# A change to a kernel

A Trainium2 kernel in raw Bass. Each change is traced through the code before it is run; then its result is given, and at the end why.

## The inputs

From the reference program:

~~~python
kernel_name = 'mk_adaln_d1_jaxref_r4_dd6f08'
~~~

The reference program's inputs, by name, type and shape:

~~~text
L0_attn_x: float32 [2, 2048, 256]
L0_attn_W: float32 [768, 256]
L0_attn_b: float32 [768]
L0_ffn_w_ln1: float32 [256]
L0_ffn_Wq: float32 [256, 1024]
L0_ffn_Wkva: float32 [256, 64]
L0_ffn_Wkvb: float32 [32, 512]
L0_ffn_Wo: float32 [1024, 256]
L0_ffn_w_ln2: float32 [256]
L0_ffn_Wgate: float32 [256, 8]
L0_ffn_expert_bias: float32 [8]
L0_ffn_Wg: float32 [8, 256, 128]
L0_ffn_Wu: float32 [8, 256, 128]
L0_ffn_Wd: float32 [8, 128, 256]
L0_ffn_sWg: float32 [1, 256, 128]
L0_ffn_sWu: float32 [1, 256, 128]
L0_ffn_sWd: float32 [1, 128, 256]
L0_c: float32 [2, 256]
L0_wmod: float32 [256, 1536]
~~~

## The kernel

This version passes the check below. Parts that the changes do not touch are left out, as marked.

~~~python
import numpy as np
import concourse.bass as bass
from concourse import mybir
from concourse.alu_op_type import AluOpType as ALU
from contextlib import ExitStack
FP32 = mybir.dt.float32
F32R = mybir.dt.float32r
BF16 = mybir.dt.bfloat16
ACT = mybir.ActivationFunctionType
AX = mybir.AxisListType
B, T, C = 2, 2048, 256
P = 128
KT = C // P
GT = 512
NTILE = GT // P
NGRP = T // GT
HEADS = 16
HG = 4
NG = B * HEADS // HG
HD1 = C // HEADS
HD2, ROPE, LAT = 64, 32, 32
E, I = 8, 128
# ... lines 23 to 29 left out
def modulation(nc, d, m):
    with ExitStack() as ctx:
        sb = lambda n, s, t=FP32: ctx.enter_context(nc.sbuf_tensor(n, s, t))
        sem = lambda n: nc.alloc_semaphore(n)
# ... lines 34 to 43 left out
        def _(sp):
# ... lines 45 to 51 left out
            sp.dma_start(m.ebias[:, :], d["ebias"].rearrange("(a n) -> a n", a=1).broadcast_to([P, E])).then_inc(loaded, 16)
# ... lines 53 to 94 left out
def product3(pe, out, hi, lo, x_hi, x_lo, first, last, **kw):
    pe.matmul(out, lo, x_hi, start=first, stop=False, **kw)
    pe.matmul(out, hi, x_lo, start=False, stop=False, **kw)
    return pe.matmul(out, hi, x_hi, start=False, stop=last, **kw)
def split_weights(nc, name, jobs):
    with ExitStack() as ctx:
        sem = lambda n: nc.alloc_semaphore(name + n)
# ... lines 102 to 105 left out
        def _(sp):
            for n, (loads, stage, hi, lo) in enumerate(jobs):
# ... lines 108 to 110 left out
        def _(act):
            for n, (loads, stage, hi, lo) in enumerate(jobs):
# ... lines 113 to 115 left out
        def _(dve):
            for n, (loads, stage, hi, lo) in enumerate(jobs):
                dve.wait_ge(high, n + 1)
                dve.tensor_tensor(lo, stage, hi, ALU.subtract)
def project1(nc, d, m):
    with ExitStack() as ctx:
        sb = lambda n, s, t=FP32: ctx.enter_context(nc.sbuf_tensor("p1_" + n, s, t))
        sem = lambda n: nc.alloc_semaphore("p1_" + n)
# ... lines 124 to 149 left out
        def _(sp):
            with sp.Fori(0, NGRP) as i:
                for b in range(B):
                    sp.wait_ge(u_ready[b], i)
                    sp.dma_start(x[:, b], x_v[b, bass.ds(i, 1)].rearrange("a p t c -> (a p) t c")).then_inc(x_loaded[b], 16)
                for b in range(B):
                    for n in range(4):
# ... lines 157 to 159 left out
                        for s, half in enumerate((qk_hi, qk_lo)):
                            sp.dma_start(d["qk1"][n // 2, s, row:row + P, bass.ds(i * GT, GT)],
                                         half[:, r, :].bitcast(FP32)).then_inc(qk_stored[r], 16)
                    sp.wait_ge(u_ready[b], i + 1)
                    sp.dma_start(u_v[b, bass.ds(i, 1)].rearrange("a p t c -> (a p) t c"), u[:, b]).then_inc(u_stored[b], 16)
            for b in range(B):
                sp.wait_ge(u_stored[b], 16 * NGRP)
                sp.wait_ge(qk_stored[b], 16 * 2 * 4 * NGRP)
        @block.gpsimd
        def _(pool):
            with pool.Fori(0, NGRP) as i:
# ... lines 171 to 178 left out
        def _(act):
            with act.Fori(0, NGRP) as i:
# ... lines 181 to 194 left out
        def _(dve):
            with dve.Fori(0, NGRP) as i:
# ... lines 197 to 222 left out
                for b in range(B):
# ... lines 224 to 231 left out
                    for half in range(2):
                        dve.wait_ge(v_psum[half], 2 * i + b + 1)
                        dst = m.v1[:, 4 * b:4 * b + 4, bass.ds(i * NTILE + 2 * half, 2), :].rearrange("p g t f -> p t g f")
                        dve.tensor_tensor(dst, pV[:, half].rearrange("p t (g f) -> p t g f", g=4),
# ... lines 236 to 238 left out
        def _(pe):
            with pe.Fori(0, NGRP) as i:
                for b in range(B):
# ... lines 242 to 255 left out
                    for half in range(2):
                        pe.wait_ge(v_read[half], 2 * i + b)
                        for t in range(2):
                            at = P * (2 * half + t)
                            for k in range(KT):
                                mm = product3(pe, pV[:, half, t, :], hT_hi[:, b, k, at:at + P], hT_lo[:, b, k, at:at + P],
# ... lines 262 to 265 left out
def attention(nc, d, m, second):
    with ExitStack() as ctx:
        name = "a2_" if second else "a1_"
        sb = lambda n, s, t=FP32: ctx.enter_context(nc.sbuf_tensor(name + n, s, t))
        sem = lambda n: nc.alloc_semaphore(name + n)
        KH = 1 if second else HG
        SCALE = HD2 ** -0.5 if second else 1.0
        NS, NR = 3, 3 if second else 4
        STACKS = 2 if second else 1
        q = [sb(f"q{n}", [P, NGRP, HG, GT], F32R) for n in range(STACKS)]
        kmax = sb("kmax", [P, KH, T], F32R)
        kmax_first = sb("kmax_first", [P, KH, GT], F32R)
        key = [sb(f"key{n}", [P, KH, T], F32R) for n in range(STACKS)]
        MAX_ROWS = P if second else 96
# ... lines 280 to 282 left out
        rowmax = sb("rowmax", [P, 2, HG, NTILE, NGRP])
        fullmax = sb("fullmax", [P, HG * NTILE])
        neg_hi, neg_lo = sb("neg_hi", [HG * NTILE, P], F32R), sb("neg_lo", [HG * NTILE, P], F32R)
        pR = ctx.enter_context(nc.psum_tensor(name + "pR", [P, NR, GT], FP32))
        pS = ctx.enter_context(nc.psum_tensor(name + "pS", [P, NS, GT], FP32))
        pO = ctx.enter_context(nc.psum_tensor(name + "pO", [P, GT], FP32))
        if second:
# ... lines 290 to 298 left out
        q_loaded, kmax_loaded, key_loaded = ([sem(f"{n}{c}") for c in range(NGRP)] for n in ("q_loaded", "kmax_loaded", "key_loaded"))
        first_loaded = [sem("first_loaded")]
# ... lines 301 to 303 left out
        s_psum, exp_ready, pv_done = sem("s_psum"), sem("exp_ready"), sem("pv_done")
        z_added, z_psum = sem("z_added"), sem("z_psum")
        o_copied, recip_ready, out_ready = sem("o_copied"), sem("recip_ready"), sem("out_ready")
        out_stored = [sem(f"out_stored{c}") for c in range(2)]
        block = ctx.enter_context(nc.Block())
        s_bank = lambda c, kt, h: (HG * (upto(c) + kt) + h) % NS
        def bank_before(c, kt, h):
            at = HG * (upto(c) + kt) + h
            return at - NS if at >= NS else max(n for n in range(HG * STEPS) if n % NS == at % NS) - HG * STEPS
        upto = lambda c: 2 * c * (c + 1)
        STEPS = upto(NGRP)
        FILLS = 4 if second else 7
        QL = 16 * (6 if second else 4)
# ... lines 317 to 323 stand in the diff
            return sum(pool_adds[:at]) if at >= 0 else -sum(pool_adds[at:])
        score_step = lambda g, c, kt: STEPS * g + upto(c) + kt
        first_query = lambda c, kt: max(0, P * (kt - 4 * c))
        def rows(c, tiles=range(NTILE)):
            return [("R", c, h, t, kc) for t in tiles for h in range(HG) for kc in range(c + 1)]
        def chain_up(*parts):
            side, late = [], []
            for part in parts:
                side += part[:3] + late + part[3:]
                c, h, t, kc = part[-1][1:]
                late = []
                if t == NTILE - 1:
# ... lines 336 to 389 stand in the diff
        def _(sp):
            def load_q(c, g):
                cols = slice(c * GT, (c + 1) * GT)
                if second:
                    for s in range(2):
                        for k in range(2):
                            v = d["q2"][bass.ds(g, 1), s, k, :, cols].rearrange("a (h r) t -> r (a h) t", h=HG)
                            at = 64 * s + 32 * k
                            sp.dma_start(q[0][at:at + 32, c].bitcast(FP32), v).then_inc(q_loaded[c], 16)
                            if s == 0:
                                sp.dma_start(q[1][at:at + 32, c].bitcast(FP32), v).then_inc(q_loaded[c], 16)
                else:
                    for n, s in enumerate((0, 0, 1, 1)):
                        v = d["qk1"][0, s, bass.ds(64 * g, 64), cols].rearrange("(h f) t -> f h t", h=HG)
                        sp.dma_start(q[0][16 * n:16 * n + 16, c].bitcast(FP32), v).then_inc(q_loaded[c], 16)
            def load_kmax(c, g, tile=kmax, signal=kmax_loaded):
                cols = slice(c * GT, (c + 1) * GT)
                if second:
                    sp.sem_inc(sp_passed, 1)
                    for n in range(2):
                        v = d["k2"][bass.ds(g // 4, 1), 0, :, cols].rearrange("a f t -> (a f) t")
                        sp.dma_start(tile[64 * n:64 * n + 64, 0, cols].bitcast(FP32), v).then_inc(signal[c], 16)
                else:
                    for n, s in enumerate((0, 1, 0, 1)):
                        v = d["qk1"][1, s, bass.ds(64 * g, 64), cols].rearrange("(h f) t -> f h t", h=HG)
                        sp.dma_start(tile[16 * n:16 * n + 16, :, cols].bitcast(FP32), v).then_inc(signal[c], 16)
            def load_k(c, g):
                cols = slice(c * GT, (c + 1) * GT)
                if second:
                    sp.sem_inc(sp_passed, 1)
                    for n, at, s in ((0, 0, 0), (0, 64, 0), (1, 0, 1)):
                        v = d["k2"][bass.ds(g // 4, 1), s, :, cols].rearrange("a f t -> (a f) t")
                        sp.dma_start(key[n][at:at + 64, 0, cols].bitcast(FP32), v).then_inc(key_loaded[c], 16)
                else:
                    for n, s in enumerate((0, 1, 0, 1)):
                        v = d["qk1"][1, s, bass.ds(64 * g, 64), cols].rearrange("(h f) t -> f h t", h=HG)
                        sp.dma_start(key[0][16 * n:16 * n + 16, :, cols].bitcast(FP32), v).then_inc(key_loaded[c], 16)
            def store_max(c, count):
                sp.wait_ge(neg_ready, count + 1)
                for row, half in ((96, neg_hi), (97, neg_lo)):
# ... lines 430 to 440 stand in the diff
            for c in range(3):
                load_q(c, 0)
                load_kmax(c, 0)
            load_kmax(3, 0)
            for c in range(NGRP):
# ... lines 446 to 486 stand in the diff
        def _(pool):
            fills = [(t[64:P].bitcast(FP32), 0.0) for t in ((q[1], key[1]) if second else (q[0], kmax, kmax_first, key[0]))]
            fills += [(ones[:, :], 1.0)] if second else [(val[:, :, :, 16:32], 0.0), (val[:, :, :, 16:17], 1.0)]
            fills += [(key[-1][96:98].bitcast(FP32), 1.0)]
            for n, (place, value) in enumerate(fills):
                if n:
                    pool.wait_ge(filled, n)
                pool.memset(place, value).then_inc(filled, 1)
            pool.wait_ge(filled, FILLS)
            def values(c, g):
                if second:
                    src = m.lat[:, bass.ds((g // 4) * (T // P) + 4 * c, 4), :]
                    pool.tensor_copy(val[:, 4 * c:4 * c + 4, 0, :], src).then_inc(val_ready, 1)
                else:
                    src = m.v1[:, bass.ds(g, 1), 4 * c:4 * c + 4, :].rearrange("p a t (h f) -> p (a t) h f", h=HG)
                    pool.tensor_copy(val[:, 4 * c:4 * c + 4, :, 0:16], src).then_inc(val_ready, 1)
            if second:
                pool.sem_inc(z_added, EXP_CREDIT)
            def work(items, g, r):
                for item in items:
                    if item[0] == "V" and second and by_pool(*item[1:]) and item[2] > 0:
                        _, c, kt = item
                        n = score_step(g, c, kt)
                        at = first_query(c, kt)
                        pool.wait_ge(exp_ready, EXP_CREDIT + HG * n + HG)
                        before = EXP_CREDIT + ADDS * g + adds_before(upto(c) + kt)
                        if kt == 1:
                            pool.wait_ge(z_psum, 4 * g + c)
                            pool.tensor_tensor(zsum[:, :, :], prob[:, 0, :, :], prob[:, 1, :, :], ALU.add).then_inc(z_added, 1)
# ... lines 516 to 522 stand in the diff
                values(c, 0)
            run(pool, work)
        @block.scalar
        def _(act):
            act.sem_inc(exp_ready, EXP_CREDIT)
            def work(items, g, r):
                for item in items:
                    if item[0] == "S":
                        _, c, kt, h = item
                        n = score_step(g, c, kt)
                        at = first_query(c, kt)
                        if h == 0:
                            act.wait_ge(pv_done, n + 1)
                            if second:
                                done = upto(c) + kt - (2 if c and kt == 4 else 3)
                                act.wait_ge(z_added, EXP_CREDIT + ADDS * g + adds_before(done))
                        act.wait_ge(s_psum, HG * n + h + 1)
                        act.activation(prob[:, kt % 4, h, at:GT], pS[:, s_bank(c, kt, h), at:GT], ACT.Exp, scale=SCALE).then_inc(exp_ready, 1)
                    if item[0] == "E":
                        c = item[1]
                        act.wait_ge(pv_done, PV_CREDIT + score_step(g, c, 4 * c + 4))
                        act.wait_ge(out_ready, 4 * g + c)
                        act.activation(oT[:, :], pO[:, :], ACT.Copy).then_inc(o_copied, 1)
            run(act, work)
        @block.vector
# ... lines 548 to 554 stand in the diff
                    if item[0] == "R":
                        _, c, h, t, kc = item
                        used += 1
                        dve.wait_ge(r_psum, r + 1)
                        if kc < c:
                            dve.tensor_reduce(rowmax[:, c % 2, h, t, kc:kc + 1], pR[:, bank, :], axis=AX.X, op=ALU.max).then_inc(r_read, 1)
                        else:
                            n = P * (t + 1)
                            dve.sem_inc(dve_passed, 1)
                            dve.tensor_tensor_reduce(out=pR[:, bank, 0:n], in0=pR[:, bank, 0:n], in1=m.causal[:, GT - n:GT],
                                                     scale=1.0, scalar=-3e38, op0=ALU.add, op1=ALU.max,
                                                     accum_out=rowmax[:, c % 2, h, t, kc:kc + 1]).then_inc(r_read, 1)
                    if item[0] == "K":
# ... lines 568 to 570 left out
                    if item[0] == "F":
                        c = item[1]
# ... lines 573 to 575 left out
                    if item[0] == "M":
                        used += 1
                        count = max_count(items, g, item[1])
# ... lines 579 to 586 left out
                    if item[0] == "O":
                        c = item[1]
# ... lines 589 to 599 left out
                    if item[0] == "N":
                        _, c, n = item
                        piece = slice(P * n, P * n + P)
                        if n == 0:
                            dve.wait_ge(z_psum, 4 * g + c + 1)
                            dve.wait_ge(o_copied, 4 * g + c + 1)
                            dve.wait_ge(out_stored[c % 2], 16 * (2 * g + c // 2))
                        dve.reciprocal(recip[:, piece], pZ[:, piece]).then_inc(recip_ready, 1)
                        dve.wait_ge(recip_ready, 4 * (4 * g + c) + n + 1)
                        ins = dve.tensor_tensor(out[:, c % 2, piece], oT[:, piece], recip[:, piece], ALU.mult)
                        if n == NTILE - 1:
                            ins.then_inc(out_ready, 1)
            run(dve, work)
        @block.tensor
        def _(pe):
# ... lines 615 to 621 stand in the diff
                    if item[0] == "R":
                        _, c, h, t, kc = item
                        used += 1
                        step = g if c == 3 else g + 1
                        if h == 0 and t == 0:
                            if kc == 0:
                                pe.wait_ge(q_loaded[c], QL * (step + 1))
                            pe.wait_ge((kmax_loaded if c else first_loaded)[kc], KML * (step + 1))
                        pe.wait_ge(r_read, r + 1)
                        n = GT if kc < c else P * (t + 1)
                        pe.matmul(pR[:, bank, 0:n], q[0][0:MAX_ROWS, c, h, P * t:P * t + P],
                                  (kmax if c else kmax_first)[0:MAX_ROWS, h % KH, GT * kc:GT * kc + n], start=True, stop=True).then_inc(r_psum, 1)
                    if item[0] == "M":
                        used += 1
                        pe.wait_ge(r_read, r + 1)
                        pe.wait_ge(fullmax_ready, max_count(items, g, item[1]) + 1)
                        pe.transpose(pR[0:HG * NTILE, bank, 0:P], fullmax[:, :], m.eye[:, :]).then_inc(r_psum, 1)
                    if item[0] == "S":
                        _, c, kt, h = item
                        n = score_step(g, c, kt)
                        at = first_query(c, kt)
# ... lines 643 to 648 left out
                        pe.wait_ge(exp_ready, EXP_CREDIT + HG * STEPS * g + bank_before(c, kt, h) + 1)
                        bank_s = s_bank(c, kt, h)
                        for s in range(STACKS):
                            mm = pe.matmul(pS[:, bank_s, at:GT], key[s][0:rows_exp[s], h % KH, P * kt:P * kt + P],
                                           q[s][0:rows_exp[s], c, h, at:GT], start=(s == 0), stop=(s == STACKS - 1 and not diagonal))
                        if diagonal:
                            mm = pe.matmul(pS[:, bank_s, at:at + P], m.after16[:, :], m.eye16[:, :], start=False, stop=True)
                        mm.then_inc(s_psum, 1)
                    if item[0] == "V":
                        _, c, kt = item
                        n = score_step(g, c, kt)
                        at = first_query(c, kt)
# ... lines 661 to 667 left out
                        for h in range(HG):
                            mm = pe.matmul(pO[32 * h:32 * h + 32, at:GT], val[:, kt, h % KH, :], prob[:, kt % 4, h, at:GT],
                                           start=(kt == 0), stop=ends)
                        if second and not by_pool(c, kt):
# ... lines 672 to 674 left out
                            for h in range(HG):
                                mm = pe.matmul(pZ[32 * h:32 * h + 32, at:GT], ones[:, :], prob[:, kt % 4, h, at:GT],
                                               start=begins, stop=(c == 0 and kt == 3))
                        mm.then_inc(pv_done, 1)
                    if item[0] == "Z":
                        c = item[1]
                        pe.wait_ge(z_added, EXP_CREDIT + ADDS * g + adds_before(upto(c + 1)))
                        if c == 0:
                            pe.wait_ge(pv_done, PV_CREDIT + score_step(g, 0, 4))
                            pe.sem_inc(z_psum, 1)
                            continue
# ... lines 686 to 688 left out
                    if item[0] == "O":
                        used += 1
                        pe.wait_ge(r_read, r + 1)
                        pe.wait_ge(o_copied, 4 * g + item[1] + 1)
# ... lines 693 to 695 left out
                    if item[0] == "K":
# ... lines 697 to 699 left out
            run(pe, work)
def project2(nc, d, m):
    with ExitStack() as ctx:
        sb = lambda n, s, t=FP32: ctx.enter_context(nc.sbuf_tensor("p2_" + n, s, t))
        sem = lambda n: nc.alloc_semaphore("p2_" + n)
        sems = lambda n: [sem(f"{n}{b}") for b in range(2)]
        G = HEADS // HG
# ... lines 707 to 755 left out
        def _(sp):
            with sp.Fori(0, NGRP) as i:
                for b in range(B):
                    sp.wait_ge(x1_ready[b], i)
                    sp.dma_start(u[:, b], tok("u1")[b, bass.ds(i, 1)].rearrange("a p t c -> (a p) t c")).then_inc(loaded[b], 16)
                    for g in range(G):
                        src = d["o1"][4 * b + g, bass.ds(i * GT, GT)].rearrange("(t p) f -> p t f", p=P)
                        sp.dma_start(o[:, b, :, 64 * g:64 * g + 64], src).then_inc(loaded[b], 16)
                for b in range(B):
                    sp.wait_ge(xin_ready[b], i + 1)
                    sp.dma_start(tok("xin")[b, bass.ds(i, 1)].rearrange("a p t c -> (a p) t c"), xin[:, b]).then_inc(stored[b], 16)
                    for g in range(G + 1):
                        cols = bass.ds(i * GT, GT)
                        if g < G:
                            sp.wait_ge(n_lo_ready[g % 2], n_use(i, b, g) + 1)
                            sp.sem_inc(sp_passed, 1)
                            for s, half in enumerate((n_hi, n_lo)):
                                sp.dma_start(d["q2"][4 * b + g, s, 0, :, cols], half[:, g % 2, :].bitcast(FP32)).then_inc(n_stored[g % 2], 16)
                        sp.wait_ge(r_lo_ready, r_piece(i, b, g) + 1)
                        r = r_ring(b, g)
                        for s, half in enumerate((r_hi, r_lo)):
                            dst, rows = (d["q2"][4 * b + g, s, 1, :, cols], P) if g < G else (d["k2"][b, s, :, cols], 64)
                            sp.dma_start(dst, half[0:rows, r, :].bitcast(FP32)).then_inc(r_stored[r], 16)
                    sp.dma_start(tok("x1")[b, bass.ds(i, 1)].rearrange("a p t c -> (a p) t c"), x1[:, b]).then_inc(stored[b], 16)
            for b in range(B):
                sp.wait_ge(stored[b], 32 * NGRP)
                sp.wait_ge(n_stored[b], 32 * 4 * NGRP)
                sp.wait_ge(r_stored[b], 32 * 5 * NGRP)
        @block.gpsimd
        def _(pool):
            with pool.Fori(0, NGRP) as i:
# ... lines 787 to 793 left out
        def _(act):
            with act.Fori(0, NGRP) as i:
# ... lines 796 to 804 left out
                for b in range(B):
# ... lines 806 to 809 left out
                    for g in range(G + 1):
# ... lines 811 to 814 left out
                        rows = P if g < G else 64
# ... lines 816 to 818 left out
                        act.activation(r_hi[0:rows, r, :], turned[0:rows, r, :], ACT.Copy).then_inc(r_hi_ready, 1)
        @block.vector
        def _(dve):
            with dve.Fori(0, NGRP) as i:
# ... lines 823 to 858 left out
                for b in range(B):
# ... lines 860 to 863 left out
                    for g in range(G + 1):
# ... lines 865 to 867 left out
                        rows = slice(0, P) if g < G else slice(32, 64)
                        piece = r_piece(i, b, g)
                        dve.wait_ge(r_psum, piece + 1)
                        cols = bass.ds(i * GT, GT)
                        dve.tensor_tensor(by_cos[rows, :], pR[rows, 0, :], cos[rows, cols], ALU.mult)
                        if g == G:
                            dve.tensor_copy(turned[0:32, r_ring(b, g), :], pR[0:32, 0, :])
                        dve.tensor_tensor(by_sin[rows, :], pR[rows, 1, :], sin[rows, cols], ALU.mult).then_inc(r_read, 1)
                        dve.wait_ge(r_read, piece + 1)
                        dve.tensor_tensor(turned[rows, r_ring(b, g), :], by_cos[rows, :], by_sin[rows, :], ALU.add).then_inc(turned_ready, 1)
                        rows = P if g < G else 64
                        dve.wait_ge(r_hi_ready, piece + 1)
                        dve.tensor_tensor(r_lo[0:rows, r_ring(b, g), :], turned[0:rows, r_ring(b, g), :], r_hi[0:rows, r_ring(b, g), :],
                                          ALU.subtract).then_inc(r_lo_ready, 1)
                    dve.wait_ge(l_psum, 2 * i + b + 1)
                    dve.tensor_copy(m.lat[:, bass.ds(i * NTILE + b * (T // P), NTILE), :], pL[:, :, :]).then_inc(l_read, 1)
        @block.tensor
        def _(pe):
            with pe.Fori(0, NGRP) as i:
                for b in range(B):
# ... lines 888 to 895 left out
                    for t in range(NTILE):
                        at = slice(P * t, P * t + P)
                        for k in range(KT):
                            mm = product3(pe, pL[:, t, :], xT_hi[:, b, k, at], xT_lo[:, b, k, at],
# ... lines 900 to 917 left out
def fold_weights(nc, name, d, kvb, loads, jobs):
    with ExitStack() as ctx:
        sem = lambda n: nc.alloc_semaphore(name + n)
# ... lines 921 to 927 left out
        def _(sp):
# ... lines 929 to 932 left out
            for dst, src in loads:
                sp.dma_start(dst, src).then_inc(loaded, 16)
        @block.tensor
        def _(pe):
            pe.wait_ge(loaded, 16 * (HG + len(loads)))
            for n, (left, right, hi, lo) in enumerate(jobs):
# ... lines 939 to 942 left out
        def _(act):
            for n, (left, right, hi, lo) in enumerate(jobs):
# ... lines 945 to 947 left out
        def _(dve):
            for n, (left, right, hi, lo) in enumerate(jobs):
                dve.wait_ge(high, n + 1)
                dve.tensor_tensor(lo, ps[:, n % 2, 0:right.shape[-1]], hi, ALU.subtract).then_inc(low, 1)
def experts(nc, d, m):
    with ExitStack() as ctx:
        sb = lambda n, s, t=FP32: ctx.enter_context(nc.sbuf_tensor("e_" + n, s, t))
        sem = lambda n: nc.alloc_semaphore("e_" + n)
        sems = lambda n: [sem(f"{n}{b}") for b in range(2)]
        G, EX = HEADS // HG, E + 1
# ... lines 958 to 961 left out
        gate_hi, gate_lo = sb("gate_hi", [P, KT, E], F32R), sb("gate_lo", [P, KT, E], F32R)
        sel_st = sb("sel_st", [64, E, P])
        sel = sb("sel", [64, E, P], F32R)
        rank = sb("rank", [P, E])
        with ExitStack() as inner:
            st = lambda n, s, t=FP32: inner.enter_context(nc.sbuf_tensor("e_" + n, s, t))
            wo, kvb = st("wo", [P, G, C]), st("kvb", [P, G, P])
            fold_weights(nc, "e_fold", d, kvb,
                         [(wo[32 * j:32 * j + 32, :, :], d["Wo"].rearrange("(g j n) c -> j n g c", j=HG, n=HD2)[j, 0:32])
                          for j in range(HG)] + [(sel_st[:, :, :], d["sel"].rearrange("k (e p) -> k e p", e=E)),
                                                 (rank[:, :], d["rank"].rearrange("(a n) -> a n", a=1).broadcast_to([P, E]))],
                         [(kvb[:, g, :], wo[:, g, :], wo_hi[:, g, :], wo_lo[:, g, :]) for g in range(G)])
        with ExitStack() as inner:
            st = lambda n, s, t=FP32: inner.enter_context(nc.sbuf_tensor("e_" + n, s, t))
            g_st, u_st, d_st, gate_st = (st("g_st", [P, KT, EX, I]), st("u_st", [P, KT, EX, I]), st("d_st", [P, EX, C]),
                                         st("gate_st", [P, KT, E]))
            up = lambda name: d[name].rearrange("e (k p) n -> p k e n", p=P)
            split_weights(nc, "e_w", [
                ([(up("Wg")[:, k], g_st[:, k, 0:E]) for k in range(KT)] + [(up("sWg")[:, k], g_st[:, k, E:EX]) for k in range(KT)],
                 g_st[:, :, :, :], wg_hi[:, :, :, :], wg_lo[:, :, :, :]),
                ([(up("Wu")[:, k], u_st[:, k, 0:E]) for k in range(KT)] + [(up("sWu")[:, k], u_st[:, k, E:EX]) for k in range(KT)],
                 u_st[:, :, :, :], wu_hi[:, :, :, :], wu_lo[:, :, :, :]),
                ([(d["Wd"].rearrange("e p n -> p e n"), d_st[:, 0:E, :]), (d["sWd"].rearrange("e p n -> p e n"), d_st[:, E:EX, :])],
# ... lines 985 to 994 left out
        logit, pick1, pick2 = sb("logit", [P, NTILE, E]), sb("pick1", [P, NTILE, E]), sb("pick2", [P, NTILE, E])
        top, best = sb("top", [P, 2, NTILE]), sb("best", [P, NTILE])
        gap, weight = sb("gap", [P, 2, NTILE]), sb("weight", [P, 2, NTILE])
        comb = sb("comb", [P, NTILE, E])
# ... lines 999 to 1020 left out
        FRONT = ("P", "A", "N", "R", "X", "L", "W", "C")
        def order(experts_too, front):
            after = {1: "P", 2: "A", 3: "NR", 4: "X", 5: "L", 6: "W", 7: "C"}
            if not experts_too:
                return [(s, 0) for s in FRONT]
            items = []
            for j in range(EX):
                items.append(("G", j))
                if j < E:
                    items.append(("B", j))
                if j:
                    items.append(("D", j - 1))
                if front:
                    items += [(s, 0) for s in after.get(j, "")]
            return items + [("D", E), ("Y", 0)]
        PAIRS = EX + 2
        def run(eng, work):
            work(order(False, True), -1, 1, 0, 0, 0, 0)
            with eng.Fori(0, NGRP - 1) as i:
                for b in range(B):
                    work(order(True, True), i, b, i + b, 1 - b, 2 + PAIRS * (2 * i + b), b)
            i = NGRP - 1
            work(order(True, True), i, 0, i, 1, 2 + PAIRS * 2 * i, 0)
# ... lines 1044 to 1046 left out
        def _(sp):
            def work(items, i, b, fi, fb, pair, parity):
                if ("P", 0) in items:
                    fn = 2 * fi + fb
                    sp.wait_ge(o_lo_ready, fn)
                    sp.dma_start(o_st[:, :, :], d["o2"][4 * fb:4 * fb + 4, :, bass.ds(fi * GT, GT)].rearrange("g p t -> p g t")).then_inc(o_loaded, 16)
                    if ("Y", 0) in items:
                        sp.wait_ge(y_ready, 2 * i + b)
                        sp.sem_inc(sp_passed, 1)
                    sp.dma_start(xin[:, fb], tok("xin", fb, fi)).then_inc(x_loaded[fb], 16)
                    sp.dma_start(x1[:, fb], tok("x1", fb, fi)).then_inc(x_loaded[fb], 16)
                if ("Y", 0) in items:
                    sp.wait_ge(y_ready, 2 * i + b + 1)
                    sp.sem_inc(sp_passed, 1)
                    sp.dma_start(tok("out", b, i), y[:, b]).then_inc(out_stored[b], 16)
            run(sp, work)
            for b in range(B):
                sp.wait_ge(out_stored[b], 16 * NGRP)
        @block.gpsimd
        def _(pool):
            pool.memset(combT[:, :, :].bitcast(FP32), 0.0).then_inc(filled, 1)
            pool.sem_inc(p_lo_ready, RING)
            def work(items, i, b, fi, fb, pair, parity):
                n, fn = 2 * i + b, 2 * fi + fb
                for step, j in items:
                    use, s = EX * n + j, (b + j) % 2
                    if step == "P":
                        pool.wait_ge(o_hi_ready, fn + 1)
                        pool.tensor_tensor(o_lo[:, :, :], o_st[:, :, :], o_hi[:, :, :], ALU.subtract).then_inc(o_lo_ready, 1)
                    if step == "B" or step == "G" and j == E:
                        pool.wait_ge(p_hi_ready, use + 1)
                        pool.wait_ge(down_done, use + 1)
                        pool.tensor_tensor(p_lo[:, s, :], prod[:, s, :], p_hi[:, s, :], ALU.subtract).then_inc(p_lo_ready, 1)
                    if step == "Y":
                        pool.wait_ge(y_sum, n + 1)
                        pool.tensor_tensor(y[:, b], y[:, b], m.mod[:, b, 5, :].unsqueeze(1).broadcast_to([P, NTILE, C]),
                                           ALU.mult).then_inc(y_scaled, 1)
                        pool.wait_ge(y_scaled, n + 1)
                        pool.tensor_tensor(y[:, b], y[:, b], x1[:, b], ALU.add).then_inc(y_ready, 1)
            run(pool, work)
        @block.scalar
        def _(act):
            act.activation(sel[:, :, :], sel_st[:, :, :], ACT.Copy).then_inc(sel_ready, 1)
            def work(items, i, b, fi, fb, pair, parity):
                n, fn = 2 * i + b, 2 * fi + fb
                used = 0
                for step, j in items:
                    use, s = EX * n + j, (b + j) % 2
                    if step == "P":
                        act.wait_ge(o_loaded, 16 * (fn + 1))
                        act.wait_ge(x2_ready, fn)
                        act.activation(o_hi[:, :, :], o_st[:, :, :], ACT.Copy).then_inc(o_hi_ready, 1)
                    if step == "N":
                        act.wait_ge(x2_ready, fn + 1)
                        for t in range(NTILE):
                            last = act.activation(squares[:, t, :], x2[:, fb, t, :], ACT.Square, accum_out=ssq[:, t:t + 1])
                        last.then_inc(ssq_ready, 1)
                    if step == "R":
                        act.wait_ge(ms_ready, fn + 1)
                        act.activation(rms[:, :], ssq[:, :], ACT.Sqrt).then_inc(rms_ready, 1)
                    if step == "X":
                        act.wait_ge(pair_psum, pair + used + 1)
                        for k in range(KT):
                            last = act.activation(xT_hi[:, fb, k, :], pPair[:, (parity + used) % 2, k, :], ACT.Copy, scale=m.wln[:, 1, k:k + 1])
                        last.then_inc(xT_hi_ready, 1)
                    if step == "W":
                        act.wait_ge(gap_ready, fn + 1)
                        act.activation(weight[:, :, :], gap[:, :, :], ACT.Sigmoid).then_inc(weight_ready, 1)
                    if step == "C":
                        act.wait_ge(g_psum, 2 * fn + 2)
                        act.activation(combT[0:E, fb, :], pG[0:E, :], ACT.Copy).then_inc(combT_hi_ready, 1)
                    if step == "G":
                        act.wait_ge(pair_psum, pair + used + 1)
                        act.wait_ge(prod_ready, use + 1)
                        act.activation(silu[:, s, :], pPair[:, (parity + used) % 2, 0, :], ACT.Silu).then_inc(silu_ready, 1)
                    if step == "B" or step == "G" and j == E:
                        act.wait_ge(prod_ready, RING + use + 1)
                        act.wait_ge(down_done, use + 1)
                        act.activation(p_hi[:, s, :], prod[:, s, :], ACT.Copy).then_inc(p_hi_ready, 1)
                    used += step in "GAX"
            run(act, work)
        @block.vector
        def _(dve):
# ... lines 1130 to 1134 left out
            def work(items, i, b, fi, fb, pair, parity):
# ... lines 1136 to 1138 left out
                for step, j in items:
# ... lines 1140 to 1165 left out
                    if step == "L":
# ... lines 1167 to 1173 left out
                        dve.tensor_tensor(logit[:, :, :], pG[:, 0:NTILE * E].rearrange("p (t e) -> p t e", e=E),
                                          m.ebias[:, :].unsqueeze(1).broadcast_to([P, NTILE, E]), ALU.add).then_inc(g_read, 1)
# ... lines 1176 to 1196 left out
                    if step == "C":
                        dve.wait_ge(combT_hi_ready, fn + 1)
                        dve.tensor_tensor(combT[32:32 + E, fb, :], pG[0:E, :], combT[0:E, fb, :], ALU.subtract).then_inc(combT_ready, 1)
# ... lines 1200 to 1208 left out
                    if step == "B":
                        before = used - 1
                        dve.wait_ge(pair_read, RING + pair + before + 1)
                        dve.wait_ge(b_psum, E * n + j + 1)
# ... lines 1213 to 1222 left out
        def _(pe):
# ... lines 1224 to 1226 left out
            def work(items, i, b, fi, fb, pair, parity):
                n, fn = 2 * i + b, 2 * fi + fb
                used = 0
                for step, j in items:
# ... lines 1231 to 1235 left out
                    if step == "A":
                        pe.wait_ge(o_lo_ready, fn + 1)
                        for t in range(NTILE):
                            at = slice(P * t, P * t + P)
# ... lines 1240 to 1249 left out
                    if step == "L":
                        pe.wait_ge(xT_ready, fn + 1)
                        pe.wait_ge(g_read, 2 * fn + 1)
                        for t in range(NTILE):
                            at = slice(P * t, P * t + P)
# ... lines 1255 to 1271 left out
                    if step == "B":
                        pe.wait_ge(b_read, E * n + j + 1)
                        pe.matmul(pB[:, :], sel[:, j, :], combT[:, b, :], start=True, stop=True).then_inc(b_psum, 1)
                    if step == "D":
# ... lines 1276 to 1278 left out
                        for t in range(NTILE):
                            at = slice(P * t, P * t + P)
# ... lines 1281 to 1286 left out
def adaln_moe_kernel(nc, d):
# ... lines 1288 to 1291 left out
    with ExitStack() as ctx:
# ... lines 1293 to 1300 left out
        with ExitStack() as inner:
            m.v1 = inner.enter_context(nc.sbuf_tensor("v1", [P, NG, T // P, HG * HD1], FP32))
# ... lines 1303 to 1353 left out
~~~

## The check

Each version is built for the chip and then run in the instruction-level simulator with its race detector on. The run must end, and the outputs must be finite and agree with the reference within bounds. A version can fail by a data race, a semaphore race, a deadlock, NaN or inf, wrong values, a read of memory that it has not written, or a refusal by the build. The simulator fills memory that was never written with NaN and refuses most reads of bytes that still belong to an earlier tile.

## Change 1, to the kernel above

~~~diff
--- before.py
+++ after.py
@@ -317,7 +317,7 @@
         KL = 16 * (3 if second else 4)
         KML = 16 * (2 if second else 4)
         EXP_CREDIT, PV_CREDIT, R_CREDIT = HG, 4, NR
-        by_pool = lambda c, kt: c > 0 and kt != 3
+        by_pool = lambda c, kt: c > 0 and kt % 4 != 3
         pool_adds = [by_pool(c, kt) and kt > 0 for c in range(NGRP) for kt in range(4 * c + 4)]
         ADDS = sum(pool_adds)
         def adds_before(at):
@@ -336,54 +336,53 @@
                     side.append(("F", c))
                     late = [("M", c)]
             return side + late
-        def order(side_a, side_b, scores):
-            result = []
-            for mine, side in (((0, 1, 2), side_a), ((3,), side_b)):
-                main = []
-                for c in mine if scores else ():
-                    for kt in range(4 * c + 4):
-                        main += [[("S", c, kt, h)] for h in range(HG)]
-                        if c or kt:
-                            before = (c, kt - 1) if kt else (c - 1, 4 * c - 1)
-                            if before[0] in mine:
-                                main[-1].append(("V", *before))
-                                if kt == 0:
-                                    main[-1].append(("E", c - 1))
-                        if c - 1 in mine and second and kt == 1:
-                            main[-1].append(("Z", c - 1))
-                        if c - 1 in mine and second and kt == 2:
-                            for n in range(NTILE):
-                                main[n - HG].append(("N", c - 1, n))
-                        if c - 1 in mine and kt == 2 and not second:
-                            main[-1].append(("O", c - 1))
-                weights = [GT - first_query(*x[0][1:3]) for x in main]
-                if scores:
-                    main.append([("V", mine[-1], 4 * mine[-1] + 3), ("E", mine[-1])])
-                spread = max(0, len(side) - 4)
-                costs = [100 + (GT if x[0] == "R" and x[4] < x[1] else P * (x[3] + 1) if x[0] == "R" else 0) for x in side]
-                sent = 0
-                for n, items in enumerate(main):
-                    result += items
-                    goal = sum(costs[:spread]) * sum(weights[:n + 1]) / max(1, sum(weights))
-                    while sent < spread and sum(costs[:sent + 1]) <= goal + 1:
-                        result.append(side[sent])
-                        sent += 1
-                result += side[sent:]
-                if scores:
-                    result += [("Z", mine[-1])] + [("N", mine[-1], n) for n in range(NTILE)] if second else [("O", mine[-1])]
-            return result
-        first = order(chain_up(rows(0), rows(1), rows(2, (0, 1, 2))), [], False)
-        side_a, side_b = chain_up(rows(2, (3,)), rows(3), rows(0), rows(1, (0, 1))), chain_up(rows(1, (2, 3)), rows(2, (0, 1, 2)))
-        body, final = order(side_a, side_b, True), order(chain_up(rows(2, (3,)), rows(3)), [], True)
+        def order(side, scores, deferred=False):
+            main = []
+            for c in range(NGRP) if scores else ():
+                for kt in range(4 * c + 4):
+                    main += [[("S", c, kt, h)] for h in range(HG)]
+                    if c or kt:
+                        main[-1].append(("V", c, kt - 1) if kt else ("V", c - 1, 4 * c - 1))
+                    if c and kt == 0:
+                        main[-1].append(("E", c - 1))
+            if scores:
+                main.append([("V", NGRP - 1, 4 * NGRP - 1), ("E", NGRP - 1)])
+                for c in range(0 if deferred else 1, NGRP):
+                    at = HG * upto(c)
+                    if not second:
+                        main[at + 2 * HG].append(("O", c - 1))
+                        continue
+                    main[at + (HG + 3 if c else 0)].append(("Z", c - 1))
+                    for n in range(NTILE):
+                        main[at + (2 * HG + 2 * n if c else 1 + n)].append(("N", c - 1, n))
+            cost = {"R": 612, "N": 1090, "O": 600, "M": 400, "F": 200}
+            price = lambda x: 100 + P * (x[3] + 1) if x[0] == "R" and x[4] == x[1] else cost.get(x[0], 0)
+            weights = [sum(GT - first_query(*x[1:3]) for x in items if x[0] == "S") for items in main]
+            whole = sum(map(price, side)) + sum(price(x) for items in main for x in items)
+            result, side, paid = [], list(side), 0
+            for n, items in enumerate(main):
+                result += items
+                paid += sum(map(price, items))
+                while side and paid + price(side[0]) <= whole * sum(weights[:n + 1]) / max(1, sum(weights)) + 1:
+                    paid += price(side[0])
+                    result.append(side.pop(0))
+            return result + side
+        first = order(chain_up(rows(0), rows(1), rows(2, (0, 1, 2))), False)
+        side = chain_up(rows(2, (3,)), rows(3), rows(0), rows(1), rows(2, (0, 1, 2)))
+        body0, body = order(side, True), order(side, True, True)
+        final = order(chain_up(rows(2, (3,)), rows(3)), True, True)
+        final += [("Z", NGRP - 1)] + [("N", NGRP - 1, n) for n in range(NTILE)] if second else [("O", NGRP - 1)]
         bank_uses = lambda items: sum(x[0] in "RMOK" for x in items)
         body = [("K",)] * (-bank_uses(body) % NR) + body
         R_FIRST, R_BODY = bank_uses(first), bank_uses(body)
+        R_LOOP = R_FIRST + bank_uses(body0)
+        bank_at_start = {id(first): 0, id(body0): R_FIRST % NR, id(body): R_LOOP % NR, id(final): R_LOOP % NR}
         def run(eng, work):
             work(first, -1, 0)
-            with eng.Fori(0, NG - 1) as g:
-                work(body, g, R_FIRST + g * R_BODY)
-            work(final, NG - 1, R_FIRST + (NG - 1) * R_BODY)
-        r_start = [0, R_FIRST % NR, (R_FIRST + (NG - 1) * R_BODY) % NR]
+            work(body0, 0, R_FIRST)
+            with eng.Fori(0, NG - 2) as k:
+                work(body, k + 1, R_LOOP + k * R_BODY)
+            work(final, NG - 1, R_LOOP + (NG - 2) * R_BODY)
         def max_count(items, g, c):
             return c if items is first else 4 * g + (c if c >= 2 else 4 + c)
         @block.sync
@@ -430,11 +429,12 @@
                     sp.dma_start(q[-1][row:row + 1, c].bitcast(FP32), half[:, :].bitcast(FP32)).then_inc(neg_stored, 16)
             def store_out(c, g):
                 sp.wait_ge(out_ready, 4 * g + c + 1)
+                cols = slice(c % NGRP * GT, (c % NGRP + 1) * GT)
                 if second:
-                    dst = d["o2"][bass.ds(g, 1), :, c * GT:(c + 1) * GT].rearrange("a p t -> (a p) t")
+                    dst = d["o2"][bass.ds(g + min(c, 0), 1), :, cols].rearrange("a p t -> (a p) t")
                     sp.dma_start(dst, out[:, c % 2, :]).then_inc(out_stored[c % 2], 16)
                 else:
-                    dst = d["o1"][bass.ds(g, 1), c * GT:(c + 1) * GT].rearrange("a (t p) f -> p (a t) f", p=P)
+                    dst = d["o1"][bass.ds(g + min(c, 0), 1), cols].rearrange("a (t p) f -> p (a t) f", p=P)
                     sp.dma_start(dst, out[:, c % 2].rearrange("p t h f -> p t (h f)")).then_inc(out_stored[c % 2], 16)
             sp.wait_ge(filled, FILLS)
             load_kmax(0, 0, kmax_first, first_loaded)
@@ -446,41 +446,40 @@
                 load_k(c, 0)
             for c in range(2):
                 store_max(c, c)
-            with sp.Fori(0, NG - 1) as g:
+            def step(g, has_before, has_next):
                 sp.wait_ge(s_psum, HG * STEPS * g)
                 load_q(3, g)
                 store_max(2, 4 * g + 2)
-                sp.wait_ge(s_psum, HG * (STEPS * g + upto(1)))
-                load_q(0, g + 1)
-                load_kmax(0, g + 1, kmax_first, first_loaded)
+                if has_before:
+                    load_k(3, g)
+                    store_out(-1, g)
+                if has_next:
+                    sp.wait_ge(s_psum, HG * (STEPS * g + upto(1)))
+                    load_q(0, g + 1)
+                    load_kmax(0, g + 1, kmax_first, first_loaded)
                 store_out(0, g)
-                sp.wait_ge(s_psum, HG * (STEPS * g + upto(2)))
-                load_q(1, g + 1)
+                if has_next:
+                    sp.wait_ge(s_psum, HG * (STEPS * g + upto(2)))
+                    load_q(1, g + 1)
                 store_out(1, g)
                 store_max(3, 4 * g + 3)
-                for c in range(NGRP):
-                    load_kmax(c, g + 1)
-                sp.wait_ge(s_psum, HG * (STEPS * g + upto(3)))
-                load_q(2, g + 1)
+                if has_next:
+                    for c in range(NGRP):
+                        load_kmax(c, g + 1)
+                    sp.wait_ge(s_psum, HG * (STEPS * g + upto(3)))
+                    load_q(2, g + 1)
                 store_out(2, g)
-                store_max(0, 4 * g + 4)
-                for c in range(3):
-                    sp.wait_ge(s_psum, HG * (STEPS * g + upto(3) + 4 * c + 4))
-                    load_k(c, g + 1)
-                    if c == 0:
-                        store_max(1, 4 * g + 5)
-                sp.wait_ge(s_psum, HG * STEPS * (g + 1))
-                load_k(3, g + 1)
-                store_out(3, g)
-            g = NG - 1
-            sp.wait_ge(s_psum, HG * STEPS * g)
-            load_q(3, g)
-            store_max(2, 4 * g + 2)
-            store_out(0, g)
-            store_out(1, g)
-            store_max(3, 4 * g + 3)
-            store_out(2, g)
-            store_out(3, g)
+                if has_next:
+                    for c in range(3):
+                        sp.wait_ge(s_psum, HG * (STEPS * g + upto(3) + 4 * c + 4))
+                        load_k(c, g + 1)
+                        if c < 2:
+                            store_max(c, 4 * g + 4 + c)
+            step(0, False, True)
+            with sp.Fori(0, NG - 2) as k:
+                step(k + 1, True, True)
+            step(NG - 1, True, False)
+            store_out(NGRP - 1, NG - 1)
             for r in range(2):
                 sp.wait_ge(out_stored[r], 16 * 2 * NG)
         @block.gpsimd
@@ -516,7 +515,7 @@
                         else:
                             pool.wait_ge(z_added, before)
                             pool.tensor_tensor(zsum[:, :, at:GT], zsum[:, :, at:GT], prob[:, kt % 4, :, at:GT], ALU.add).then_inc(z_added, 1)
-                    if item[0] == "V" and item[1] == 3 and item[2] % 4 == 3 and items is body:
+                    if item[0] == "V" and item[1] == 3 and item[2] % 4 == 3 and items is not final:
                         pool.wait_ge(pv_done, PV_CREDIT + score_step(g, 3, item[2]) + 1)
                         values(item[2] // 4, g + 1)
             for c in range(NGRP):
@@ -548,7 +547,7 @@
         def _(dve):
             dve.sem_inc(r_read, R_CREDIT)
             def work(items, g, r0):
-                bank0 = r_start[0 if items is first else 1 if items is body else 2]
+                bank0 = bank_at_start[id(items)]
                 used = 0
                 for item in items:
                     r, bank = r0 + used, (bank0 + used) % NR
@@ -615,7 +614,7 @@
             pe.sem_inc(pv_done, PV_CREDIT)
             pe.wait_ge(filled, FILLS)
             def work(items, g, r0):
-                bank0 = r_start[0 if items is first else 1 if items is body else 2]
+                bank0 = bank_at_start[id(items)]
                 used = 0
                 for item in items:
                     r, bank = r0 + used, (bank0 + used) % NR
~~~

### Trace

1. The diff, hunk by hunk.
 - `by_pool` becomes `kt % 4 != 3`, so steps kt = 7, 11, 15 move from the pool adds (`zsum`, `z_added`) to PE sums in `pZ`.
 - `order` takes one `side` list and spreads it by price over all four chunks. Z, N and O of chunk 3 are deferred to the next group as c = -1. There are now `first`, `body0`, `body` and `final`, and `bank_at_start` replaces `r_start` (pR banks).
 - `run` peels group 0 and loops NG-2 = 6 times.
 - `store_out` gets `cols` and `g + min(c, 0)`, for c = -1.
 - The SP body becomes `step(g, has_before, has_next)`. `load_k(3, g)` and the store of chunk 3 move into the next step.
 - `values` runs for `items is not final`. `bank0` is looked up by id on DVE and PE.

2. `by_pool`. For c = 1 the adds fall at kt = 1, 2, 4, 5, 6; kt = 0 is folded into the kt = 1 add. ACT reuses slot kt%4. At kt = 4 it waits for `adds_before(upto(c) + 2)`, which covers the kt = 1 add that reads slot 0. At other steps `done = n - 3` covers step n-4. PE's read of kt = 7 is covered by `pv_done >= n + 1` with credit 4. Is `begins` true only at kt = 3 for c > 0? Its line is in 672 to 674, left out, so nothing is claimed about it.

3. Index c = -1. In `store_out(-1, g)`: wait `out_ready >= 4g`, cols 1536:2048, group g-1, out slot -1 % 2 = 1. In N: `z_psum >= 4g`, `o_copied >= 4g`, `out_stored[1] >= 16*(2g-1)`, `recip_ready >= 4*(4g-1)+n+1`. These are the values chunk 3 of group g-1 would give. Z(-1) waits for `ADDS * g + adds_before(0)`, all adds of the earlier groups. The arithmetic agrees.

4. Does Z(-1) or N(-1) meet a new writer of `pZ`? Z(-1) sits in main entry 0 and N(-1, n) in entries 1 to 4. V(0,0) stands in entry 7, later on PE. Its wait for the reciprocals is in left-out lines. `zsum` is next overwritten at c = 1, kt = 1, after `z_psum >= 4g + 1`, which Z(0) raises only after `pv_done` of later matmuls. MATMULs complete in program order, so Z(-1)'s read is over by then.

5. Banks. After `first` the count is R_FIRST; after `body0`, R_LOOP; each `body` is padded by K items to a multiple of NR, so `R_LOOP % NR` holds for every trip and for `final`. `id()` keys are taken after `body` is rebound. In this the counts and banks stay together.

6. Next the placement of M. S(c) of group g needs the max rows of (c, g): `store_max` writes rows 96 and 97 of `q[-1][..., c]` after `neg_ready >= count + 1`, and these come from M(c). PE runs its list in order, so M(c) has to stand before S(c,0,0) in the same list, for c = 2 and 3.
 Weights: chunk 0 has 4*(512+384+256+128) = 5120, chunk 1 has 13312, chunk 2 has 21504, chunk 3 has 29696; total 69632. Cumulative shares are 0.0735, 0.2647, 0.5735, 1.

7. `body`, second attention. Side prices: rows(2,(3,)) 12*612 = 7344; rows(3) 48*612 + 4*1680 = 36096; rows(0) 6720; rows(1) 16512; rows(2,(0,1,2)) 18960; four F and four M 2400. Sum 88032, with 16 N at 1090 = 17440, whole = 105472.
 M(3) is reached after side price 7344+200+36096+400+200+684+400 = 45324. With 12 N before chunk 3 (13080) that is 58404, against 0.5735*105472 = 60488. M(3) stands before S(3,0,0), narrowly.
 M(2): 7344+200+1836+400 = 9780, plus 8720 = 18500, against 27916. It holds.
 `body0`: whole = 101112; M(3) 45324+8720 = 54044 against about 57990. It holds.
 First attention, `body`: whole = 88032+2400 = 90432; 45324+1800 = 47124 against about 51860. It holds.

8. Does `final` hold too? Its side is `chain_up(rows(2, (3,)), rows(3))`. After rows(3) there is no further part, so `return side + late` puts M(3) as the very last item. Side price: 7344+36096+4*300 = 44640.
 First attention: four O items give 2400, whole = 47040. At the end of chunk 2 the limit is 0.5735*47040, about 26980. All side items up to M(3) need 44640 plus 1800. So S(3,0,0) is emitted while a large part of rows(3) is unsent, and F(3) and M(3) come late in chunk 3.
 Before the change, `final` had its side spread over `mine = (0, 1, 2)`, with `result += side[sent:]` before chunk 3, so M(3) came first. That guarantee is gone.

9. Trace at g = 7, first attention. The only source of the max for chunk 3 of group 7 is M(3) in `final`, count 4*7+3 = 31. SP in `step(7, True, False)` passes `store_out(1, 7)`, then `store_max(3, 31)` waits for `neg_ready >= 32`. DVE gives that only after PE's transpose for M(3), which PE's list holds after S(3,0,0). S(3,0,0) reads `q[0][0:rows_exp[0], 3, h, ...]`, with the max rows 96 and 97. SP's store increments `neg_stored`, so its consumer is PE; the wait belongs to lines 643 to 648, left out. With that wait PE stops at S(3,0,0) for a store that needs an instruction behind it in its own queue. Without it, SP's DMA write and the matmul read of these rows would be unordered, so the wait is the reading that fits.

10. Could another engine break the circle? The DVE items R(3) wait for `r_psum` of matmuls behind the blocked S. ACT waits for `s_psum`. SP is at `neg_ready`. None can move. In the second attention even M(2) is late: 18500 against 0.2647*62080 = 16430. The first attention stops before that matters.

11. Remaining: SP order in the loop. `load_k(3, g)` follows `store_max(2, 4g+2)`, whose M(2) stands before S(2,0,0), and key 3's first new reader is S(3,0,0). `load_q(0, g+1)` itself waits only for the S of chunk 0, and R(0) stands late in chunk 2. No cycle appears there.

12. Weighing. The groups 0 to 6 order their max work in time, by computed margins. In `final` the price spread pushes R(3), F(3) and M(3) behind the scores that need them, on every schedule. The forecast is a deadlock in the last group of the first attention; a race there is the lesser possibility, should the unseen wait be absent.

Verdict before the run: it deadlocks (chance of passing: 5 in 100).

### Result

The version deadlocked.

~~~text
DeadlockException: Deadlock detected!
simulate(): machine quiescent with 12 timeline(s) still parked — deadlock:
  Core 0: DVE waits for PE, PE waits for SP, SP waits for DVE.
  The program has branches, so an instruction said to be still to come may never run.
  Core 0: DVE is stuck at I-4468 (TensorReduce, kernel.py:559): a1_r_psum (Sem117) is 1309 and must be >= 1310. PE I-8121 (Matmult, kernel.py:631) would add 1, but comes 3 instructions after I-8116, where PE is stuck; 34 more instructions would add to it.
  Core 0: PE is stuck at I-8116 (EventSemaphore, just before kernel.py:651): a1_neg_stored (Sem122) is 992 and must be >= 1024. SP I-1125 (DMACopy, kernel.py:429) would add 16, but SP is stuck at it; 1 more instruction would add to it.
  Core 0: SP is stuck at I-1125 (DMACopy, kernel.py:429): a1_neg_r
~~~

## Trying a fix

Steps 8 and 9 found this: PE's `a1_neg_stored` 992 of 1024 is store 32, `store_max(3, 31)`; DVE's R(3) needs r_psum 1310. SP's line is cut at `a1_neg_r`. `order` must send the side list through M(c) before S(c), c = 2 and 3; this also mends step 10's M(2).

~~~diff
--- before.py
+++ after.py
@@ -362,4 +362,7 @@
             result, side, paid = [], list(side), 0
             for n, items in enumerate(main):
+                while items[0][0] == "S" and items[0][1] >= 2 and ("M", items[0][1]) in side:
+                    paid += price(side[0])
+                    result.append(side.pop(0))
                 result += items
                 paid += sum(map(price, items))
~~~

The loop places M(2) and M(3) ahead of their scores in `final`; in `body0` and `body` they already stand there, so those lists and the bank counts stay. M(0) and M(1) serve the next group and are not forced. The main risk is a fault hidden so far in the second attention, where the deferred Z(-1) and N(-1) and the new `pZ` sums meet left-out waits. The printed counts agree, so a pass is more likely than not. Chance of passing: 72 in 100.

The patched version passed the check.

The deadlock is gone, and the second attention shows no fault; the patched version was not run on a chip. The `while` loop cures the cycle: M(2) and M(3) are sent before the scores that need their rows. It gives up price pacing in `final` there; in the first attention the t = 2 and 3 rows of chunk 3 now all stand before S(3,0,0). No run tested the peeled group or the deferred Z alone.

## Why change 1 failed

A price budget gives no order between M(c) and S(c,0,0); PE's in-order list has to. Before the change `result += side[sent:]` gave it for chunk 3. The cycle lies in the code's own waits and in program order; the Trainium skill's page "Debugging Trainium Hangs" names unsatisfiable semaphore waits as a cause, so a chip would hang as well (not run).

The trace in hindsight. Step 8 decided it, and its sums hold. Step 9 inferred the `neg_stored` wait from left-out lines, and the message confirms it. Step 11 is false in "key 3's first new reader is S(3,0,0)": `key[s]` is read at `P * kt:P * kt + P`, which reaches columns 1536 and up only at kt = 12, so the reader is S(3,12,0). Step 10's late M(2) in the second attention was not reached in the failing run; the patched version moves it too. Steps 2 and 4 left `begins` and the waits before V(0,0) open; the patched version passed with them, though their lines stay unseen.

To carry over. When a rewrite paces producer items among consumers by a price budget, recompute for every list built, the shortened last one above all, that each item which a consumer waits for, directly or through other engines, and which runs on the consumer's own in-order engine stands before the consumer there.
